# A change to a kernel

A Trainium2 kernel in Tile for eight cores. Each change is traced through the code before it is run; then its result is given, and at the end why.

## The inputs

From the reference program:

~~~python
kernel_name = 'mk_cond_resid_d1_seqx_r2_372cbf'
_drawn_inputs = setup_float32
def setup_float32(seed: int=0):
    np.random.seed(seed)
    _w = jnp.asarray
    def _rec_inputs():
        import jax
        import jax.numpy as jnp
        _rk = jax.random.key(0)
        x = -0.0003929 + 0.9999 * jax.random.normal(jax.random.fold_in(_rk, 1), (128, 128, 512), jnp.float32)
        _lenS = 128 - jax.random.randint(jax.random.fold_in(_rk, 7), (128,), 0, max(1, 128 // 4) + 1, jnp.int32)
        _lenS2 = 128 - jax.random.randint(jax.random.fold_in(_rk, 8), (128,), 0, max(1, 128 // 4) + 1, jnp.int32)
        cond_1024 = 0.00782532 + 1.00527 * jax.random.normal(jax.random.fold_in(_rk, 11), (128, 512), jnp.float32)
        return (x, cond_1024)
    x, cond_1024 = _rec_inputs()
    def _L0_cond_setup():
        import jax, jax.numpy as jnp
        import numpy as np
        EPS = 1e-08
        key = jax.random.key(0)
        ks = jax.random.split(key, 8)
        B, S, D, H = (8, 1024, 512, 512)
        scale = 1.0 / np.sqrt(D)
        return {'input_seq': jax.random.normal(ks[0], (B, S, D), dtype=jnp.float32), 'initial_hidden': jax.random.normal(ks[1], (B, H), dtype=jnp.float32), 'W_f': jax.random.normal(ks[2], (H, D), dtype=jnp.float32) * scale, 'b_f': jnp.zeros((H,), dtype=jnp.float32), 'W_i': jax.random.normal(ks[3], (H, D), dtype=jnp.float32) * scale, 'b_i': jnp.zeros((H,), dtype=jnp.float32), 'W_h': jax.random.normal(ks[4], (H, D), dtype=jnp.float32) * scale, 'b_h': jnp.zeros((H,), dtype=jnp.float32)}
    _L0_cond_all = _L0_cond_setup()
    _L0_cond_in = {k: v for k, v in _L0_cond_all.items() if k in ('W_f', 'b_f', 'W_i', 'b_i', 'W_h', 'b_h')}
    del _L0_cond_all
    return {'x': x, 'cond_1024': cond_1024, 'L0_cond_W_f': _L0_cond_in['W_f'], 'L0_cond_b_f': _L0_cond_in['b_f'], 'L0_cond_W_i': _L0_cond_in['W_i'], 'L0_cond_b_i': _L0_cond_in['b_i'], 'L0_cond_W_h': _L0_cond_in['W_h'], 'L0_cond_b_h': _L0_cond_in['b_h']}
def setup_float32(seed=0):
    import zlib
    import numpy as np
    out = dict(_drawn_inputs(seed))
    spreads = {'L0_cond_b_f': (0.0, 2.0), 'L0_cond_b_i': (0.0, 2.0), 'L0_cond_b_h': (0.0, 2.0)}
    factors = {'L0_cond_W_f': 3.734, 'L0_cond_W_i': 3.713}
    for name, (base, spread) in spreads.items():
        noise = np.random.default_rng([zlib.crc32(name.encode()), seed]).standard_normal(out[name].shape)
        drawn = base * np.exp(spread * noise) if base else spread * noise
        out[name] = jnp.asarray(drawn.astype(out[name].dtype))
    for name, factor in factors.items():
        out[name] = (out[name] * factor).astype(out[name].dtype)
    return out
def setup_inputs():
    return {k: jnp.asarray(v).astype(jnp.bfloat16) for k, v in setup_float32(0).items()}
~~~

## The kernel

This version passes the check below.

~~~python
import math
from concourse import mybir, bass, replica_groups as rg
from concourse.masks import make_identity, make_upper_triangular, make_lower_triangular
f32 = mybir.dt.float32
bf = mybir.dt.bfloat16
ALU = mybir.AluOpType
AF = mybir.ActivationFunctionType
ET = mybir.EngineType
EPS = 1e-8
K60 = 2.0 ** -60
CLAMP = 1e22
NBATCH = 16
CHUNKS = [
    [(0, 0, 256), (1, 0, 256), (0, 256, 512), (1, 256, 512)],
    [(2, 0, 512)],
    [(3, 0, 512)],
    [(4, 0, 512)],
    [(5, 0, 512)],
    [(6, 0, 512)],
    [(7, 0, 512)],
    [(8, 0, 512)],
    [(9, 0, 512)],
    [(10, 0, 512)],
    [(11, 0, 512)],
    [(12, 0, 512)],
    [(13, 0, 256)],
    [(13, 256, 512)],
    [(14, 0, 256)],
    [(14, 256, 512)],
    [(15, 0, 256)],
    [(15, 256, 384), (15, 384, 512)],
]
UNITS = [u for c in CHUNKS for u in c]
NU = len(UNITS)
NC = len(CHUNKS)
CHUNK_OF = {u: (c, i) for c, us in enumerate(CHUNKS) for i, u in enumerate(us)}
SEP = {c for c, us in enumerate(CHUNKS) if len(us) > 1 and us[0][0] == us[-1][0]}
SPLIT = list(range(NC - 2, NC))
NSEND = NC + sum(len(CHUNKS[c]) - 1 for c in SEP)
def chunk_shape(c):
    us = CHUNKS[c]
    return us[-1][0] - us[0][0] + 1, us[-1][2] - us[0][1]
ON_DVE = {('ux', 0), ('lr', 1), ('qr', 2), ('ux', 2), ('qr', 3), ('ux', 4), ('lr', 6), ('lr', 7), ('ux', 8), ('ux', 9), ('lr', 10), ('qr', 13), ('lr', 14), ('qr', 17), ('lr', 18), ('qr', 18), ('lr', 19), ('qr', 19), ('ux', 19), ('ux', 20), ('lr', 21), ('qr', 21), ('ux', 21)}
ON_POOL = {('B', 0), ('B', 3), ('B', 6), ('V', 7), ('B', 7), ('B', 8), ('V', 9), ('B', 10), ('V', 11), ('B', 11), ('V', 13), ('V', 15), ('V', 16), ('V', 17), ('V', 18), ('V', 19), ('B', 19), ('V', 20)}
UX_PE = [13, 14, 16, 17, 18]
OUT_ACT = [13, 14, 16, 17, 18]
V_ACT = [1, 3, 4, 5, 8]
LEAD = [0, 1, 2, 3, 4, 5, 6, 7, 8, 9, 10, 11, 12, 13, 14, 15, 16, 17, 17, 19, 19, 21]
ORDER_HEAD = """
i.0 bias.0 f.1 exp.0 i.1 cl.0 bias.1 V.0 f.2 exp.1 B.0 i.2 cl.1 bias.2 E.0 V.1 f.3 N.0 B.1 h.0 ln.0 E.1 h.1 q.0 r.0 lr.0 i.3 N.1 exp.2 q.1 h.2 qr.0
ln.1 cl.2 h.3 V.2 q.2 r.1 bias.3 B.2 lr.1 bias.4 qr.1 exp.3 E.2 f.4 N.2 cl.3 ln.2 q.3 S3.0 i.4 V.3 lr.2 ex.0 r.2 B.3 zu.0 S3.1 exp.4 h.4 qr.2 ux.0 E.3
ex.1 N.3 C.0 bias.5 cl.4 ln.3 zu.1 S3.2 f.5 q.4 V.4 ux.1 r.3 out.0 lr.3 ex.2 B.4 C.1 i.5 qr.3 out.1 zu.2 E.4 S3.3 exp.5 C.2 h.5
"""
ORDER = """
ux.2 N.4 ex.3 cl.5 bias.6 ln.4 out.2 f.6 zu.3 q.5 ux.3 V.5 C.3 lr.4 i.6 r.4 B.5 out.3 E.5 h.6 send.0 exp.6 qr.4 N.5 S3.4 cl.6 ln.5 bias.7 V.6 q.6 f.7
B.6 ex.4 i.7 lr.5 r.5 E.6 zu.4 h.7 exp.7 qr.5 N.6 ux.4 S3.5 ln.6 cl.7 bias.8 q.7 V.7 C.4 ex.5 f.8 lr.6 B.7 out.4 r.6 S3.6 zu.5 send.1 i.8 qr.6 ex.6 E.7
N.7 h.8 ux.5 exp.8 zu.6 C.5 ln.7 cl.8 ux.6 C.6 bias.9 out.5 f.9 V.8 q.8 send.2 r.7 lr.7 B.8 i.9 out.6 qr.7 E.8 h.9 exp.9 N.8 send.3 S3.7 cl.9 ln.8
bias.10 q.9 V.9 f.10 ex.7 B.9 lr.8 E.9 i.10 r.8 zu.7 qr.8 N.9 S3.8 exp.10 h.10 ux.7 ex.8 cl.10 bias.11 V.10 q.10 C.7 ln.9 B.10 f.11 zu.8 out.7 r.9 lr.9
C.8 i.11 ux.8 E.10 send.4 out.8 S3.9 qr.9 exp.11 h.11 N.10 ex.9 send.5 cl.11 bias.12 V.11 q.11 f.12 ln.10 zu.9 B.11 ux.9 i.12 r.10 lr.10 qr.10 E.11 C.9
exp.12 h.12 out.9 N.11 send.6 S3.10 cl.12 ln.11 bias.13 q.12 f.13 V.12 ex.10 lr.11 B.12 i.13 E.12 r.11 zu.10 h.13 qr.11 exp.13 N.12 S3.11 ln.12 ux.10
cl.13 bias.14 q.13 C.10 ex.11 f.14 V.13 out.10 lr.12 B.13 r.12 zu.11 i.14 E.13 send.7 ux.11 C.11 exp.14 N.13 h.14 qr.12 out.11 ln.13 bias.15 S3.12
cl.14 Cx.13 send.8 V.14 ex.12 f.15 q.14 lr.13 B.14 i.15 r.13 zu.12 h.15 exp.15 E.14 S3.13 ux.12 qr.13 bias.16 ex.13 C.12 N.14 f.16 out.12 ln.14 i.16
zu.13 h.16 send.9 cl.15 exp.16 Cx.14 lr.14 C.13 V.15 r.14 q.15 S3.14 out.13 B.15 qr.14 cl.16 bias.17 E.15 ex.14 f.17 N.15 send.10 q.16 i.17 ln.15 V.16
zu.14 h.17 exp.17 B.16 lr.15 C.14 E.16 r.15 cl.17 f.18 qr.15 N.16 out.14 i.18 ln.16 V.17 q.17 Cx.16 send.11 B.17 S3.15 exp.18 h.18 lr.16 E.17 ex.15
cl.18 bias.19 N.17 r.16 V.18 f.19 zu.15 ln.17 qr.16 B.18 S3.16 E.18 C.15 i.19 r.17 ux.15 q.18 ex.16 N.18 h.19 lr.17 out.15 exp.19 zu.16 Cx.17 ln.18
send.12 S3.17 cl.19 qr.17 C.16 V.19 ex.17 f.20 q.19 i.20 B.19 lr.18 r.18 h.20 zu.17 out.16 S3.18 exp.20 E.19 Cx.18 send.13 C.17 ex.18 qr.18 bias.21
N.19 f.21 out.17 cl.20 zu.18 ln.19 i.21 V.20 h.21 q.20 send.14 B.20 C.18 exp.21 lr.19 r.19 E.20 out.18 S3.19 cl.21 N.20 send.15 V.21 ex.19 qr.19 B.21
q.21 ln.20 E.21 zu.19 r.20 lr.20 N.21 C.19 ux.19 ln.21 qr.20 S3.20 out.19 ex.20 lr.21 send.16 r.21 zu.20 S3.21 qr.21 ux.20 ex.21 C.20 out.20 zu.21
pre.20 ux.21 C.21 out.21 send.17
"""
def input_shard_spec():
    ax = ("core_a", "core_b", "hbm")
    return {"x": (ax, None, None), "cond_1024": (ax, None)}
def kernel(tc, ins, outs):
    nc = tc.nc
    x, h0 = ins["x"], ins["cond_1024"]
    W = [ins["L0_cond_W_f"], ins["L0_cond_W_i"], ins["L0_cond_W_h"]]
    Bv = [ins["L0_cond_b_f"], ins["L0_cond_b_i"], ins["L0_cond_b_h"]]
    out = outs[0]
    out_r = out.rearrange("(r b) s d -> s r b d", r=8)
    pe, act, dve, pool = nc.tensor, nc.scalar, nc.vector, nc.gpsimd
    act.preload_act_table_set("natural_log_exp_and_others")
    with tc.tile_pool(name="const", bufs=1) as cp, tc.tile_pool(name="work", bufs=2) as wp, tc.tile_pool(
        name="ps", bufs=1, space=bass.MemoryType.PSUM
    ) as pp:
        recv = [cp.tile([128, 7, *chunk_shape(c)], bf, name=f"recv{c}") for c in range(NC)]
        WT = [cp.tile([128, 4, 512], bf, name=f"WT{g}") for g in range(3)]
        ident = cp.tile([128, 128], bf, name="ident")
        up = cp.tile([128, 128], bf, name="up")
        lo = cp.tile([128, 128], bf, name="lo")
        kb = cp.tile([128, 1], f32, name="kb")
        kr = cp.tile([128, 1], f32, name="kr")
        kb1 = cp.tile([128, 1], f32, name="kb1")
        kb2 = cp.tile([128, 1], f32, name="kb2")
        ones = cp.tile([128, 128], bf, name="ones")
        bias = cp.tile([128, 512], bf, name="bias")
        xs, qhs = {}, {}
        def load_x(b, eng=nc.sync):
            t = wp.tile([128, 512], bf, name="xt", bufs=8)
            eng.dma_start(out=t[:], in_=x[b])
            xs[b] = t
        def load_h(b):
            t = wp.tile([128, 1024], bf, name="qh", bufs=6)
            nc.sync.dma_start(out=t[:, 512:1024], in_=h0[b, :].partition_broadcast(128))
            qhs[b] = t
        T = {}
        def fi_dst(i, g):
            lead = LEAD[i]
            if g == 2:
                n = UNITS[i][0] if i < 4 else lead
                c0 = 0 if i < 4 else UNITS[lead][1]
                return T["cd", n][:, UNITS[i][1] - c0 : UNITS[i][2] - c0]
            c0 = UNITS[lead][1]
            cs = slice(UNITS[i][1] - c0, UNITS[i][2] - c0)
            return T["fi", lead][g][:, cs] if i == 2 else T["fi", lead][:, g, cs]
        def wt_(name, i, shape, dt, bufs):
            pad = [128, 2, 512] if len(shape) == 3 else [128, 512]
            T[name, i] = wp.tile(shape, dt, name=name, padded_shape=pad, bufs=bufs)
            return T[name, i]
        def x_T(b, n):
            t = cp.tile([128, 4, 128 * n], bf, name=f"xT{b}")
            for k in range(n):
                T["xT", b + k] = t[:, :, 128 * k : 128 * k + 128]
                T["xTo", b + k] = t[:].rearrange("p k s -> p (k s)")[:, 512 * k : 512 * k + 512].rearrange("p (o h) -> p o h", o=1)
            return t
        def load_xT(b):
            nc.sync.dma_start_transpose(out=x_T(b, 2)[:], in_=x[b : b + 2].rearrange("b s d -> (b s) d"))
        def e_T(b):
            tp = T["xtp", b] = pp.tile([128, 4, 128], bf, name="C", padded_shape=[128, 8, 128], bufs=2)
            for k in range(4):
                pe.transpose(tp[:, k], xs[b][:, 128 * k : 128 * k + 128], ident[:])
        def e_ev(b):
            act.copy(x_T(b, 1)[:], T["xtp", b][:])
        def e_alloc(i, gs=(0, 2)):
            if 0 in gs:
                if i == 2:
                    T["fi", i] = [pp.tile([128, 512], f32, name="C", bufs=2) for _ in range(2)]
                else:
                    T["fi", i] = pp.tile([128, 2, 512], f32, name="ps" if i in (0, 3) else "fi")
            if 2 in gs:
                T["cd", i] = pp.tile([128, 512], f32, name="cd", bufs=2)
        def bias_mm(dst, g, lo_, hi_, start, shared=False):
            pe.matmul(dst, lhsT=ones[32 * g : 32 * g + 1, :], rhs=bias[32 * g : 32 * g + 1, lo_:hi_], start=start, stop=shared or not start, skip_group_check=shared, tile_position=(32 * g, 0))
        def e_bias(i):
            b, lo_, hi_ = UNITS[i]
            if i > 3:
                hi_ = max(UNITS[j][2] for j in range(NU) if LEAD[j] == i)
                e_alloc(i)
                for g in range(2):
                    bias_mm(T["fi", i][:, g, 0 : hi_ - lo_], g, lo_, hi_, True, LEAD.count(i) > 1)
                bias_mm(T["cd", i][:, 0 : hi_ - lo_], 2, lo_, hi_, True, LEAD.count(i) > 1)
                return
            for g in range(2):
                bias_mm(fi_dst(i, g), g, lo_, hi_, False)
            if i < 2:
                e_alloc(i, (2,))
                bias_mm(T["cd", i][:], 2, 0, 512, True, True)
        def e_gate(i, g):
            b, lo_, hi_ = UNITS[i]
            first = i < 4 and g < 2
            shared = g == 2 if i < 4 else LEAD.count(LEAD[i]) > 1
            for k in range(4):
                pe.matmul(fi_dst(i, g), lhsT=T["xT", b][:, k], rhs=WT[g][:, k, lo_:hi_], start=first and k == 0, stop=not first and k == 3, skip_group_check=shared)
        def width(i):
            return UNITS[i][2] - UNITS[i][1]
        def e_exp(i):
            w = width(i)
            ac = wt_("ac", i, [128, 2, w], bf, 2)
            if i == 2:
                for g in range(2):
                    act.activation(ac[:, g], T["fi", i][g][:, 0:w], AF.Exp, scale=-1.0)
            else:
                c0 = UNITS[i][1] - UNITS[LEAD[i]][1]
                act.activation(ac[:], T["fi", LEAD[i]][:, :, c0 : c0 + w], AF.Exp, scale=-1.0)
        def e_cl(i):
            ac = T["ac", i]
            dve.tensor_scalar(ac[:], ac[:], CLAMP, None, ALU.min)
        def e_V(i):
            v = wt_("v", i, [128, width(i)], bf, 2)
            if i in V_ACT:
                act.activation(v[:], T["ac", i][:, 0], AF.Copy, bias=1.0, scale=EPS)
                return
            (pool if ("V", i) in ON_POOL else dve).tensor_scalar(v[:], T["ac", i][:, 0], EPS, 1.0, ALU.mult, ALU.add)
        def e_B(i):
            B = wt_("B", i, [128, width(i)], bf, 2)
            (pool if ("B", i) in ON_POOL else dve).tensor_tensor(B[:], T["ac", i][:, 1], T["v", i][:], ALU.mult)
        def e_E(i):
            ne = wt_("ne", i, [128, 2, width(i)], f32, 2)
            if ("E", i) in ON_POOL:
                pool.tensor_tensor(ne[:, 1], T["ac", i][:, 0], T["B", i][:], ALU.add)
                return
            dve.scalar_tensor_tensor(ne[:, 1], T["ac", i][:, 0], 1.0, T["B", i][:], ALU.add, ALU.add)
        def e_N(i):
            ne = T["ne", i]
            dve.scalar_tensor_tensor(ne[:, 0], ne[:, 1], EPS, T["ac", i][:, 1], ALU.mult, ALU.add)
        def e_q(i):
            w = width(i)
            q = wt_("q", i, [128, w], bf, 2)
            dve.scalar_tensor_tensor(q[:], T["ac", i][:, 0], 1.0, fi_dst(i, 2), ALU.add, ALU.mult)
        def e_ln(i):
            lt = wt_("lt", i, [128, 2, width(i)], f32, 2)
            if ("E", i) in ON_POOL:
                act.activation(lt[:, 1], T["ne", i][:, 1], AF.Ln, bias=kb2[:, 0:1], scale=K60)
                act.activation(lt[:, 0], T["ne", i][:, 0], AF.Ln, bias=kb1[:, 0:1], scale=K60)
                return
            act.activation(lt[:], T["ne", i][:], AF.Ln, bias=kb[:, 0:1], scale=K60)
        def e_r(i):
            r = wt_("r", i, [128, width(i)], bf, 2)
            act.activation(r[:], T["lt", i][:, 1], AF.Exp, bias=kr[:, 0:1], scale=-1.0)
        def eng_of(name, i):
            return dve if (name, i) in ON_DVE else pool
        def e_lr(i):
            l = wt_("lr", i, [128, width(i)], bf, 2)
            eng_of("lr", i).tensor_tensor(l[:], T["lt", i][:, 0], T["lt", i][:, 1], ALU.subtract)
        def e_qr(i):
            b, lo_, hi_ = UNITS[i]
            eng_of("qr", i).tensor_tensor(qhs[b][:, lo_:hi_], T["q", i][:], T["r", i][:], ALU.mult)
        def e_S3(i):
            w = width(i)
            ps = T["ps", i] = pp.tile([128, 2, 512], f32, name="ps")
            pe.matmul(ps[:, 0, 0:w], lhsT=lo[:], rhs=T["lr", i][:], start=True, stop=True)
            pe.matmul(ps[:, 1, 0:w], lhsT=up[:], rhs=T["lr", i][:], start=True, stop=True)
        def e_ex(i):
            w = width(i)
            ex = wt_("ex", i, [128, 2, w], bf, 2)
            act.activation(ex[:], T["ps", i][:, :, 0:w], AF.Exp)
        def e_zu(i):
            b, lo_, hi_ = UNITS[i]
            t = wt_("zu", i, [128, 2, width(i)], bf, 2)
            qh = qhs[b][:].rearrange("p (t h) -> p t h", t=2)[:, :, lo_:hi_]
            dve.tensor_tensor(t[:], T["ex", i][:], qh, ALU.mult)
        def e_ux(i):
            b, lo_, hi_ = UNITS[i]
            y = wt_("ux", i, [128, width(i)], bf, 2)
            eng_of("ux", i).tensor_tensor(y[:], T["zu", i][:, 1], xs[b][:, lo_:hi_], ALU.add)
        def e_Cx(i):
            b, lo_, hi_ = UNITS[i]
            C = T["C", i] = pp.tile([128, 512], f32, name="C", bufs=2)
            pe.matmul(C[:, 0 : width(i)], lhsT=ident[:], rhs=xs[b][:, lo_:hi_], start=True, stop=False)
        def e_C(i):
            w = width(i)
            if i in UX_PE:
                C = T["C", i]
                pe.matmul(C[:, 0:w], lhsT=up[:], rhs=T["zu", i][:, 0], start=False, stop=False)
                pe.matmul(C[:, 0:w], lhsT=ident[:], rhs=T["zu", i][:, 1], start=False, stop=True)
                return
            C = T["C", i] = pp.tile([128, 512], f32, name="C", bufs=2)
            pe.matmul(C[:, 0:w], lhsT=up[:], rhs=T["zu", i][:, 0], start=True, stop=True)
        def e_out(i):
            w = width(i)
            c, k = CHUNK_OF[UNITS[i]]
            b, lo_, hi_ = UNITS[i]
            c0 = lo_ - CHUNKS[c][0][1]
            if c in SEP:
                os_[c, c0] = wp.tile([128, 1, w], bf, name=f"os{i}", bufs=1)
                dst = os_[c, c0][:, 0]
            else:
                if c not in os_ and width(i) == 512 and len(CHUNKS[c]) == 1:
                    os_[c] = T["xTo", b]
                if c not in os_:
                    os_[c] = wp.tile([128, *chunk_shape(c)], bf, name=f"ot{c}", bufs=1)
                dst = os_[c][:, b - CHUNKS[c][0][0], c0 : c0 + w]
            if i not in UX_PE:
                dve.tensor_tensor(dst, T["C", i][:, 0:w], T["ux", i][:], ALU.add)
            elif i in OUT_ACT:
                act.copy(dst, T["C", i][:, 0:w])
            else:
                dve.tensor_copy(dst, T["C", i][:, 0:w])
        os_ = {}
        tps = {}
        def load_wT(g, hf):
            nc.sync.dma_start_transpose(out=WT[g][:, :, 256 * hf : 256 * hf + 256], in_=W[g][256 * hf : 256 * hf + 256])
        def load_b(g):
            pool.dma_start(out=bias[32 * g : 32 * g + 1, :], in_=Bv[g].rearrange("(o h) -> o h", o=1))
        def dummies(n):
            for k in range(n):
                pe.matmul(warm[:, 0, 0:128], lhsT=ones[:], rhs=ones[:], start=True, stop=True)
        def e_f(i):
            if 0 < i < 4:
                e_alloc(i, (0,))
            e_gate(i, 0)
        fns = dict(T=e_T, ev=e_ev, bias=e_bias, f=e_f, i=lambda i: e_gate(i, 1), h=lambda i: e_gate(i, 2), exp=e_exp, cl=e_cl, V=e_V, B=e_B, E=e_E, N=e_N, q=e_q, ln=e_ln, r=e_r, lr=e_lr, qr=e_qr, S3=e_S3, ex=e_ex, zu=e_zu, ux=e_ux, C=e_C, Cx=e_Cx, out=e_out)
        def emit(order):
            for w in order.split():
                name, i = w.split(".")
                i = int(i)
                if name == "f" and UNITS[i][1] == 0:
                    b = UNITS[i][0]
                    if b + 4 < NBATCH and b > 3:
                        load_x(b + 4)
                    if b + 3 < NBATCH and b > 2:
                        load_h(b + 3)
                fns[name](i)
        with tc.manual_schedule(engines={ET.PE, ET.DVE, ET.Activation, ET.SP, ET.Pool}):
            load_x(0)
            load_x(1, pool)
            for hf in range(2):
                for g in range(2):
                    load_wT(g, hf)
            for hf in range(2):
                load_wT(2, hf)
            for v in "t2 h0 t4 h1 t6 t8 t10 h2 x2 t12 t14 h3 x3 h4 x4 h5 x5 x6 x7".split():
                dict(t=load_xT, h=load_h, x=load_x)[v[0]](int(v[1:]))
            make_identity(nc, ident[:])
            for g in range(3):
                load_b(g)
            make_upper_triangular(nc, up[:])
            make_lower_triangular(nc, lo[:])
            dve.memset(ones[:], 1.0)
            dve.memset(kb[:], K60)
            dve.memset(kb1[:], K60 * (1.0 + EPS))
            dve.memset(kb2[:], 2.0 * K60)
            dve.memset(kr[:], -60.0 * math.log(2.0))
            warm = pp.tile([128, 2, 512], f32, name="fi")
            dummies(20)
            e_T(0)
            e_ev(0)
            dummies(5)
            e_alloc(0, (0,))
            e_gate(0, 0)
            e_T(1)
            e_ev(1)
            emit(ORDER_HEAD)
            pool.memset(recv[0][:, 0, 0, 0:1], 0.0)
        with tc.collective(replica_groups=[list(range(8))], shared_outs=[r[:] for r in recv], sems=NC + 1 + len(SPLIT)) as cc:
            def exchange(c, part=None):
                us = CHUNKS[c]
                h_lo, h_hi = us[0][1], us[-1][2]
                nb = chunk_shape(c)[0]
                last = c == NC - 1
                if c in SEP:
                    cs = slice(UNITS[part][1] - h_lo, UNITS[part][2] - h_lo)
                    final = UNITS[part] == us[-1]
                else:
                    cs, final = slice(0, h_hi - h_lo), True
                pieces = len(us) if c in SEP else 1
                if last:
                    u = UNITS[part] if c in SEP else (us[0][0], h_lo, h_hi)
                    o = os_[c, u[1] - h_lo] if c in SEP else os_[c]
                    act.dma_start(out=out_r[:, 0, u[0] : u[0] + nb, u[1] : u[2]], in_=o[:])
                for arm in tc.SwitchCoreId([ET.Pool, ET.SP] if final else [ET.Pool], n=128):
                    rank = arm.logical % 8
                    base = arm.logical - rank
                    dstc = rg.logical_to_physical_core_id(base, 0)
                    masks = [rg.get_dma_mask_from_physical(rg.logical_to_physical_core_id(base + r, 0), dstc) for r in range(8)]
                    sems = [cc.sems[NC + 1 + SPLIT.index(c)] if c in SPLIT and r >= 4 else cc.sems[c] for r in range(8)]
                    if rank != 0:
                        a = rg.CoreAddress.from_physical(dstc)
                        cc.remote_dma(recv[c][:, rank - 1, :, cs], os_[c, cs.start][:] if c in SEP else os_[c][:], remote_sem=sems[rank], local_sem=cc.sems[NC], pid=a.pnc, routing_id=a.rid, dma_engine_mask=masks[rank])
                        if last and final:
                            cc.wait_inc(cc.sems[NC], NSEND * bin(masks[rank]).count("1"), acquire_for_writing=[o[:] for o in os_.values()], block_collective=True)
                    elif final:
                        if c == 0:
                            cc.wait_entry_barrier(synchronizes=[])
                        b0 = us[0][0]
                        for r0, r1 in ((1, 4), (4, 8)) if c in SPLIT else ((1, 8),):
                            cc.wait_inc(sems[r0], pieces * sum(bin(m).count("1") for m in masks[r0:r1]), acquire=[recv[c][:, r0 - 1 : r1 - 1]])
                            for i in range(nb):
                                nc.sync.dma_start(out=out_r[:, r0:r1, b0 + i, h_lo:h_hi], in_=recv[c][:, r0 - 1 : r1 - 1, i])
                            if r0 == 1 and not last:
                                for u in us if c in SEP else us[:1]:
                                    hs = slice(u[1], u[2]) if c in SEP else slice(h_lo, h_hi)
                                    o = os_[c, u[1] - h_lo] if c in SEP else os_[c]
                                    nc.sync.dma_start(out=out_r[:, 0, b0 : b0 + nb, hs], in_=o[:])
            fns["send"] = lambda c: exchange(c, NU - 1)
            fns["pre"] = lambda i: exchange(CHUNK_OF[UNITS[i]][0], i)
            with tc.manual_schedule(engines={ET.PE, ET.DVE, ET.Activation, ET.Pool}):
                emit(ORDER)
~~~

## The check

Each version is built for the chip and then run in the instruction-level simulator with its race detector on. The run must end, and the outputs must be finite and agree with the reference within bounds. A version can fail by a data race, a semaphore race, a deadlock, NaN or inf, wrong values, a read of memory that it has not written, or a refusal by the build. The simulator fills memory that was never written with NaN and refuses most reads of bytes that still belong to an earlier tile. Tile gives a tile its slot at its first write; tiles of one tag take their slots in the order in which the code first writes them, while other ready work may be reordered; a deadlock over slots is found when the kernel is built.

## Change 1, to the kernel above

~~~diff
--- before.py
+++ after.py
@@ -22,7 +22,8 @@
     [(9, 0, 512)],
     [(10, 0, 512)],
     [(11, 0, 512)],
-    [(12, 0, 512)],
+    [(12, 0, 256)],
+    [(12, 256, 512)],
     [(13, 0, 256)],
     [(13, 256, 512)],
     [(14, 0, 256)],
@@ -35,38 +36,39 @@
 NC = len(CHUNKS)
 CHUNK_OF = {u: (c, i) for c, us in enumerate(CHUNKS) for i, u in enumerate(us)}
 SEP = {c for c, us in enumerate(CHUNKS) if len(us) > 1 and us[0][0] == us[-1][0]}
-SPLIT = list(range(NC - 2, NC))
+SPLIT = list(range(NC - 3, NC))
 NSEND = NC + sum(len(CHUNKS[c]) - 1 for c in SEP)
 def chunk_shape(c):
     us = CHUNKS[c]
     return us[-1][0] - us[0][0] + 1, us[-1][2] - us[0][1]
-ON_DVE = {('ux', 0), ('lr', 1), ('qr', 2), ('ux', 2), ('qr', 3), ('ux', 4), ('lr', 6), ('lr', 7), ('ux', 8), ('ux', 9), ('lr', 10), ('qr', 13), ('lr', 14), ('qr', 17), ('lr', 18), ('qr', 18), ('lr', 19), ('qr', 19), ('ux', 19), ('ux', 20), ('lr', 21), ('qr', 21), ('ux', 21)}
-ON_POOL = {('B', 0), ('B', 3), ('B', 6), ('V', 7), ('B', 7), ('B', 8), ('V', 9), ('B', 10), ('V', 11), ('B', 11), ('V', 13), ('V', 15), ('V', 16), ('V', 17), ('V', 18), ('V', 19), ('B', 19), ('V', 20)}
-UX_PE = [13, 14, 16, 17, 18]
-OUT_ACT = [13, 14, 16, 17, 18]
-V_ACT = [1, 3, 4, 5, 8]
-LEAD = [0, 1, 2, 3, 4, 5, 6, 7, 8, 9, 10, 11, 12, 13, 14, 15, 16, 17, 17, 19, 19, 21]
+ON_DVE = {('lr', 0), ('qr', 0), ('ux', 0), ('qr', 1), ('qr', 2), ('ux', 2), ('lr', 3), ('ux', 3), ('ux', 4), ('lr', 5), ('ux', 5), ('ux', 7), ('lr', 8), ('qr', 9), ('lr', 10), ('qr', 10), ('ux', 10), ('ux', 12), ('qr', 13), ('lr', 15), ('ux', 15), ('lr', 17), ('lr', 20), ('qr', 20), ('lr', 21), ('ux', 21), ('lr', 22), ('qr', 22)}
+ON_POOL = {('E', 2), ('E', 3), ('V', 4), ('B', 5), ('V', 6), ('E', 6), ('E', 9), ('V', 11), ('B', 11), ('E', 11), ('V', 12), ('B', 12), ('V', 14), ('B', 14), ('V', 16), ('B', 16), ('V', 18), ('B', 18), ('V', 21), ('B', 21), ('E', 22)}
+UX_PE = [13, 14, 16, 17, 19, 20, 22]
+OUT_ACT = [13, 16, 19]
+V_ACT = [1, 2, 3, 7, 8, 19, 22]
+LEAD = [0, 1, 2, 3, 4, 5, 6, 7, 8, 9, 10, 11, 12, 13, 14, 15, 16, 16, 18, 18, 20, 21, 22]
 ORDER_HEAD = """
-i.0 bias.0 f.1 exp.0 i.1 cl.0 bias.1 V.0 f.2 exp.1 B.0 i.2 cl.1 bias.2 E.0 V.1 f.3 N.0 B.1 h.0 ln.0 E.1 h.1 q.0 r.0 lr.0 i.3 N.1 exp.2 q.1 h.2 qr.0
-ln.1 cl.2 h.3 V.2 q.2 r.1 bias.3 B.2 lr.1 bias.4 qr.1 exp.3 E.2 f.4 N.2 cl.3 ln.2 q.3 S3.0 i.4 V.3 lr.2 ex.0 r.2 B.3 zu.0 S3.1 exp.4 h.4 qr.2 ux.0 E.3
-ex.1 N.3 C.0 bias.5 cl.4 ln.3 zu.1 S3.2 f.5 q.4 V.4 ux.1 r.3 out.0 lr.3 ex.2 B.4 C.1 i.5 qr.3 out.1 zu.2 E.4 S3.3 exp.5 C.2 h.5
+i.0 bias.0 f.1 exp.0 i.1 cl.0 bias.1 V.0 f.2 exp.1 B.0 E.0 i.2 cl.1 bias.2 N.0 f.3 V.1 ln.0 B.1 h.0 E.1 r.0 lr.0 h.1 q.0 i.3 N.1 exp.2 q.1 h.2 ln.1
+qr.0 cl.2 h.3 q.2 V.2 lr.1 bias.3 r.1 bias.4 B.2 exp.3 qr.1 f.4 E.2 cl.3 q.3 V.3 N.2 S3.0 i.4 B.3 ln.2 E.3 ex.0 h.4 lr.2 N.3 exp.4 zu.0 ux.0 C.0 S3.1
+r.2 out.0 bias.5 ln.3 cl.4 f.5 qr.2 V.4 q.4 ex.1 r.3 B.4 i.5 lr.3 qr.3 zu.1 E.4 S3.2 ux.1 exp.5 C.1 h.5 N.4
 """
 ORDER = """
-ux.2 N.4 ex.3 cl.5 bias.6 ln.4 out.2 f.6 zu.3 q.5 ux.3 V.5 C.3 lr.4 i.6 r.4 B.5 out.3 E.5 h.6 send.0 exp.6 qr.4 N.5 S3.4 cl.6 ln.5 bias.7 V.6 q.6 f.7
-B.6 ex.4 i.7 lr.5 r.5 E.6 zu.4 h.7 exp.7 qr.5 N.6 ux.4 S3.5 ln.6 cl.7 bias.8 q.7 V.7 C.4 ex.5 f.8 lr.6 B.7 out.4 r.6 S3.6 zu.5 send.1 i.8 qr.6 ex.6 E.7
-N.7 h.8 ux.5 exp.8 zu.6 C.5 ln.7 cl.8 ux.6 C.6 bias.9 out.5 f.9 V.8 q.8 send.2 r.7 lr.7 B.8 i.9 out.6 qr.7 E.8 h.9 exp.9 N.8 send.3 S3.7 cl.9 ln.8
-bias.10 q.9 V.9 f.10 ex.7 B.9 lr.8 E.9 i.10 r.8 zu.7 qr.8 N.9 S3.8 exp.10 h.10 ux.7 ex.8 cl.10 bias.11 V.10 q.10 C.7 ln.9 B.10 f.11 zu.8 out.7 r.9 lr.9
-C.8 i.11 ux.8 E.10 send.4 out.8 S3.9 qr.9 exp.11 h.11 N.10 ex.9 send.5 cl.11 bias.12 V.11 q.11 f.12 ln.10 zu.9 B.11 ux.9 i.12 r.10 lr.10 qr.10 E.11 C.9
-exp.12 h.12 out.9 N.11 send.6 S3.10 cl.12 ln.11 bias.13 q.12 f.13 V.12 ex.10 lr.11 B.12 i.13 E.12 r.11 zu.10 h.13 qr.11 exp.13 N.12 S3.11 ln.12 ux.10
-cl.13 bias.14 q.13 C.10 ex.11 f.14 V.13 out.10 lr.12 B.13 r.12 zu.11 i.14 E.13 send.7 ux.11 C.11 exp.14 N.13 h.14 qr.12 out.11 ln.13 bias.15 S3.12
-cl.14 Cx.13 send.8 V.14 ex.12 f.15 q.14 lr.13 B.14 i.15 r.13 zu.12 h.15 exp.15 E.14 S3.13 ux.12 qr.13 bias.16 ex.13 C.12 N.14 f.16 out.12 ln.14 i.16
-zu.13 h.16 send.9 cl.15 exp.16 Cx.14 lr.14 C.13 V.15 r.14 q.15 S3.14 out.13 B.15 qr.14 cl.16 bias.17 E.15 ex.14 f.17 N.15 send.10 q.16 i.17 ln.15 V.16
-zu.14 h.17 exp.17 B.16 lr.15 C.14 E.16 r.15 cl.17 f.18 qr.15 N.16 out.14 i.18 ln.16 V.17 q.17 Cx.16 send.11 B.17 S3.15 exp.18 h.18 lr.16 E.17 ex.15
-cl.18 bias.19 N.17 r.16 V.18 f.19 zu.15 ln.17 qr.16 B.18 S3.16 E.18 C.15 i.19 r.17 ux.15 q.18 ex.16 N.18 h.19 lr.17 out.15 exp.19 zu.16 Cx.17 ln.18
-send.12 S3.17 cl.19 qr.17 C.16 V.19 ex.17 f.20 q.19 i.20 B.19 lr.18 r.18 h.20 zu.17 out.16 S3.18 exp.20 E.19 Cx.18 send.13 C.17 ex.18 qr.18 bias.21
-N.19 f.21 out.17 cl.20 zu.18 ln.19 i.21 V.20 h.21 q.20 send.14 B.20 C.18 exp.21 lr.19 r.19 E.20 out.18 S3.19 cl.21 N.20 send.15 V.21 ex.19 qr.19 B.21
-q.21 ln.20 E.21 zu.19 r.20 lr.20 N.21 C.19 ux.19 ln.21 qr.20 S3.20 out.19 ex.20 lr.21 send.16 r.21 zu.20 S3.21 qr.21 ux.20 ex.21 C.20 out.20 zu.21
-pre.20 ux.21 C.21 out.21 send.17
+ex.2 cl.5 bias.6 ln.4 out.1 S3.3 q.5 f.6 V.5 ex.3 zu.2 lr.4 r.4 ux.2 C.2 i.6 zu.3 out.2 B.5 ux.3 S3.4 exp.6 C.3 h.6 qr.4 E.5 ex.4 out.3 N.5 bias.7
+send.0 f.7 zu.4 ln.5 cl.6 C.4 ux.4 V.6 i.7 q.6 r.5 B.6 qr.5 lr.5 h.7 exp.7 out.4 E.6 S3.5 cl.7 bias.8 q.7 V.7 f.8 send.1 ex.5 N.6 B.7 i.8 ln.6 zu.5 E.7
+C.5 exp.8 h.8 ux.5 lr.6 N.7 r.6 out.5 bias.9 ln.7 f.9 qr.6 cl.8 V.8 S3.6 send.2 q.8 r.7 lr.7 i.9 B.8 ex.6 E.8 qr.7 h.9 exp.9 zu.6 N.8 S3.7 ux.6 cl.9
+C.6 ln.8 bias.10 V.9 q.9 f.10 ex.7 B.9 lr.8 E.9 i.10 r.8 out.6 zu.7 S3.8 send.3 exp.10 qr.8 N.9 h.10 ex.8 ux.7 cl.10 C.7 bias.11 q.10 ln.9 f.11 V.10
+out.7 B.10 r.9 i.11 lr.9 zu.8 E.10 C.8 send.4 exp.11 h.11 qr.9 ux.8 N.10 S3.9 cl.11 ln.10 out.8 bias.12 V.11 f.12 q.11 send.5 ex.9 B.11 lr.10 i.12 r.10
+zu.9 E.11 qr.10 S3.10 exp.12 C.9 ux.9 h.12 N.11 ex.10 cl.12 bias.13 V.12 out.9 ln.11 f.13 q.12 B.12 zu.10 r.11 i.13 send.6 E.12 lr.11 ux.10 C.10 exp.13
+h.13 N.12 qr.11 out.10 ln.12 S3.11 cl.13 bias.14 send.7 V.13 f.14 ex.11 q.13 lr.12 i.14 B.13 r.12 zu.11 h.14 exp.14 qr.12 S3.12 E.13 C.11 cl.14 ex.12
+bias.15 N.13 f.15 ux.11 q.14 ln.13 i.15 zu.12 V.14 h.15 out.11 B.14 exp.15 C.12 ux.12 Cx.13 r.13 send.8 cl.15 bias.16 E.14 lr.13 f.16 V.15 N.14 out.12
+i.16 ln.14 B.15 S3.13 send.9 qr.13 exp.16 lr.14 Cx.14 E.15 h.16 r.14 q.15 ex.13 qr.14 f.17 N.15 cl.16 i.17 q.16 V.16 ln.15 zu.13 S3.14 B.16 h.17 exp.17
+lr.15 r.15 C.13 E.16 ex.14 qr.15 cl.17 bias.18 N.16 out.13 S3.15 V.17 zu.14 f.18 ln.16 send.10 q.17 B.17 C.14 ex.15 lr.16 i.18 E.17 r.16 out.14 h.18
+N.17 exp.18 qr.16 zu.15 S3.16 ln.17 Cx.16 send.11 cl.18 f.19 ux.15 V.18 q.18 ex.16 C.15 i.19 lr.17 B.18 r.17 out.15 S3.17 zu.16 qr.17 exp.19 h.19 E.18
+ex.17 C.16 send.12 cl.19 N.18 Cx.17 V.19 bias.20 q.19 f.20 out.16 B.19 ln.18 zu.17 send.13 i.20 E.19 r.18 lr.18 C.17 N.19 exp.20 h.20 out.17 qr.18
+ln.19 S3.18 cl.20 Cx.19 V.20 bias.21 send.14 ex.18 q.20 f.21 lr.19 B.20 i.21 r.19 zu.18 h.21 exp.21 qr.19 E.20 S3.19 C.18 cl.21 bias.22 N.20 ex.19
+ux.18 f.22 q.21 ln.20 i.22 zu.19 V.21 h.22 out.18 B.21 exp.22 C.19 lr.20 r.20 Cx.20 send.15 E.21 out.19 S3.20 cl.22 N.21 V.22 send.16 qr.20 ex.20 B.22
+q.22 E.22 ln.21 zu.20 N.22 r.21 C.20 lr.21 ln.22 qr.21 S3.21 out.20 ex.21 lr.22 Cx.22 send.17 r.22 zu.21 S3.22 qr.22 ux.21 C.21 ex.22 out.21 zu.22
+pre.21 C.22 out.22 send.18
 """
 def input_shard_spec():
     ax = ("core_a", "core_b", "hbm")
@@ -257,6 +259,8 @@
             else:
                 if c not in os_ and width(i) == 512 and len(CHUNKS[c]) == 1:
                     os_[c] = T["xTo", b]
+                if c not in os_ and w == 256 and len(CHUNKS[c]) == 1 and halves:
+                    os_[c] = halves.pop(0)
                 if c not in os_:
                     os_[c] = wp.tile([128, *chunk_shape(c)], bf, name=f"ot{c}", bufs=1)
                 dst = os_[c][:, b - CHUNKS[c][0][0], c0 : c0 + w]
@@ -267,6 +271,7 @@
             else:
                 dve.tensor_copy(dst, T["C", i][:, 0:w])
         os_ = {}
+        halves = []
         tps = {}
         def load_wT(g, hf):
             nc.sync.dma_start_transpose(out=WT[g][:, :, 256 * hf : 256 * hf + 256], in_=W[g][256 * hf : 256 * hf + 256])
@@ -321,6 +326,7 @@
             e_T(1)
             e_ev(1)
             emit(ORDER_HEAD)
+            halves += [T["xTo", b][:, :, 256 * k : 256 * k + 256] for b in range(2) for k in range(2)]
             pool.memset(recv[0][:, 0, 0, 0:1], 0.0)
         with tc.collective(replica_groups=[list(range(8))], shared_outs=[r[:] for r in recv], sems=NC + 1 + len(SPLIT)) as cc:
             def exchange(c, part=None):
~~~

### Trace

1. The hunks, in order.
   - CHUNKS: batch 12 becomes two 256-column chunks, so NU goes 22→23 and NC 18→19, and `recv` gains a tile.
   - SPLIT covers three chunks, which raises the `sems` count.
   - ON_DVE, ON_POOL, UX_PE, OUT_ACT, V_ACT and LEAD are re-drawn. `E` moves to Pool for five units for the first time.
   - ORDER_HEAD and ORDER are re-drawn. They touch PSUM tags ps, fi, cd, C and every two-slot work tag.
   - `e_out`: a 256-wide single-unit chunk takes its output buffer from `halves`.
   - `halves = []` is added, then filled with four [128,1,256] views of xT0 and xT1 after ORDER_HEAD.

2. Unit numbers. Units 0-3 are chunk 0 and units 4-13 are batches 2-11. Units 14,15 are batch 12, 16,17 batch 13, 18,19 batch 14, and 20,21,22 batch 15. LEAD has 23 entries, with 17→16 and 19→18. Bias words above 3 must exist exactly for the leads: ORDER has bias.14, 15, 16, 18, 20, 21, 22 and no bias.17 or bias.19. For lead 16, `hi_` is 512 and one start=True bias matmul clears each bank before f.16 and f.17 accumulate with start=False. Consistent.

3. Semaphores. `sems=NC + 1 + len(SPLIT)` is 19+1+3 = 23. Arrivals use 0-18, local completions use 19, and SPLIT chunks 16, 17, 18 use 20-22. Chunk 18 is the only SEP chunk, so NSEND = 20. ORDER contains send.0 to send.18 plus pre.21, which makes 20 remote sends. The receiver multiplies by `pieces` = 2 only for chunk 18. Chunk 16 splits ranks 1-3 and 4-7 identically at sender (`r >= 4`) and receiver (`(1, 4), (4, 8)`). Counts agree.

4. Does each send follow its output? send.0 follows out.0 to out.3. send.10 follows out.13, send.11 follows out.14, send.12 follows out.15, send.16 follows out.19, send.17 follows out.20, pre.21 follows out.21, and send.18 follows out.22. `exchange(c, NU - 1)` passes part 22, the last unit of chunk 18, so `final` is true there. No missing `os_` key.

5. PSUM. The tags are ps (2 banks), fi (2), cd (2×1) and C (2×1), eight in all as before.
   - fi has one slot: bias.14 follows exp.13, bias.15 follows exp.14, bias.16 follows exp.15, bias.18 follows exp.17, bias.20 follows exp.19, bias.21 follows exp.20, bias.22 follows exp.21.
   - cd: bias.16 needs q.14, bias.18 needs q.15, bias.20 needs q.16 and q.17, bias.21 needs q.19, bias.22 needs q.20. All are emitted earlier.
   - ps: S3.0 follows exp.3 (unit 3 uses ps), and S3.(i+1) follows ex.i throughout, for example ex.21 before S3.22.

6. Could the early `Cx` words lock the two C slots? The UX_PE units 13, 14, 16, 17, 19, 20, 22 each have a Cx word, and ux exists only for the others. Cx.13 follows out.11, Cx.14 follows out.12, Cx.16 follows out.13, and C.15 follows out.14. Cx.17 comes before out.16 but after out.15, so one slot is free. Even if it took Cx.16's slot, C.16 is already ahead of it on PE, and out.16 on ACT needs nothing later from PE. Cx.19 follows out.17, Cx.20 follows out.18, and Cx.22 follows out.20. No cycle.

7. Work tags hold two slots, so the reuse at i+2 must not wait in a ring.
   - ac: exp.4 follows N.2 and q.2, exp.8 follows N.6, exp.16 follows N.14 and q.14, exp.22 follows N.20 and q.20.
   - ne: E.2 follows ln.0, E.11 follows ln.9, E.22 follows ln.20.
   - lt: ln.4 follows r.2 and lr.2; ln.22 follows lr.20 and r.20.
   - lr: lr.3 follows S3.1; lr.22 follows S3.20.
   - q and r: q.2 follows qr.0, q.8 follows qr.6, q.22 follows qr.20.
   - zu: zu.15 follows C.13; zu.22 follows C.20.
   
   Within a unit every writer precedes its reader: for unit 22, V, B, E, N, ln, lr, r, S3, qr, ex, zu, C, out in that sequence. These close by emission order.

8. Is `E` on Pool right? `pool.tensor_tensor(ne[:, 1], T["ac", i][:, 0], T["B", i][:], ALU.add)` leaves out the 1. The denominator is then Ln(K60·ne1 + 2·K60), and kb2 is set to 2·K60. The numerator `ne[:,1]*EPS + ac` is short by EPS, which `kb1` = K60(1+EPS) restores up to rounding. Both constants are memset before the order starts. The operands are SBUF tiles, so Pool's lack of a PSUM port does not matter. The largest B is about 1e22·1e14 = 1e36, which is finite in bf16. Algebra matches the other branch.

9. `halves`. x_T(0,1) and x_T(1,1) make `xTo` a [128,1,512] view, so the four pieces are [128,1,256]. Chunk 0's outputs in the head never reach the new branch, since `len(CHUNKS[c]) == 1` is false. Units 14-17 pop the four, and 18, 19, 20 then find the list empty and take `wp` tiles. `dst` is `[:, 0, 0:256]`, and recv's [128,1,256] agrees with the send.

10. Do old readers still need xT0 or xT1? Their last reader is h.3, in ORDER_HEAD, far ahead of out.14, and Tile orders the WAR. Does out.15 overwrite bytes still being sent for chunk 11? The views cover columns 0-255 and 256-511 of xT0: disjoint bytes. The final `acquire_for_writing` covers every view in `os_`.

11. Paired xT tiles mix two batches, so `xTo` of an even batch overlaps weights input of the odd one. out.4 follows h.5, out.6 follows h.7, out.8 follows h.9, out.10 follows h.11, out.12 follows h.13. Batch 12 no longer uses its `xTo`. Nothing is overwritten early.

12. Space in bytes per partition: recv 114688, WT 12288, masks and ones 1024, bias 1024, xT 16384, xt 8192, qh 12288, other two-slot tags 40960, small scalars about 160 if padded. That is 207008. The outputs were 2048+2560+512 = 5120 and are now 2048+1536+512 = 4096. The total is about 211104 against about 208 KiB, smaller than before.

13. Loads. f.14 is the only batch-12 word with column 0, so load_h(15) runs once. Its qh slot waits for batch 9's zu.11; SP is outside the manual engines, and zu.11 does not need that load. Closed.

14. Weighing: no fault was found. The riskiest new access is out.14 to out.17 writing into xT0 and xT1, closed by h.3 being emitted in ORDER_HEAD and by the disjoint 256-column slices. The remaining doubt is slot order across the long re-drawn lists. The forecast is that the version passes.

Verdict before the run: it passes the check (chance of passing: 88 in 100).

### Result

The version passed the check.

## Why change 1 passed

A near version read memory that it had not written, or went out of bounds:

~~~text
concourse.bass_interp.WorkerFailure: Worker process crashed during simulation: 1 (exit code 1)
Worker 1 raised RuntimeError: Attempt to read data for sbuf tensor ot0_411 (id: 93) accessed memory that's partially uninitialized
~~~

From that version to this one (the hunks that bear on the fault; one other is left out):

~~~diff
--- before.py
+++ after.py
@@ -51,9 +51,9 @@
 i.0 bias.0 f.1 exp.0 i.1 cl.0 bias.1 V.0 f.2 exp.1 B.0 E.0 i.2 cl.1 bias.2 N.0 f.3 V.1 ln.0 B.1 h.0 E.1 r.0 lr.0 h.1 q.0 i.3 N.1 exp.2 q.1 h.2 ln.1
 qr.0 cl.2 h.3 q.2 V.2 lr.1 bias.3 r.1 bias.4 B.2 exp.3 qr.1 f.4 E.2 cl.3 q.3 V.3 N.2 S3.0 i.4 B.3 ln.2 E.3 ex.0 h.4 lr.2 N.3 exp.4 zu.0 ux.0 C.0 S3.1
-r.2 out.0 bias.5 ln.3 cl.4 f.5 qr.2 V.4 q.4 ex.1 lr.3 r.3 B.4 i.5 zu.1 qr.3 E.4 S3.2 ux.1 exp.5 C.1 N.4 h.5
+r.2 out.0 bias.5 ln.3 cl.4 f.5 qr.2 V.4 q.4 ex.1 r.3 B.4 i.5 lr.3 qr.3 zu.1 E.4 S3.2 ux.1 exp.5 C.1 h.5 N.4
 """
 ORDER = """
-out.1 ln.4 cl.5 bias.6 q.5 f.6 ex.2 lr.4 V.5 r.4 zu.2 S3.3 ux.2 i.6 qr.4 ex.3 B.5 zu.3 S3.4 exp.6 ux.3 E.5 C.2 C.3 h.6 out.3 ex.4 N.5 send.0 bias.7
-out.2 ln.5 f.7 zu.4 cl.6 ux.4 r.5 C.4 V.6 q.6 i.7 qr.5 B.6 lr.5 h.7 exp.7 E.6 out.4 S3.5 cl.7 bias.8 send.1 N.6 V.7 f.8 ex.5 q.7 B.7 i.8 ln.6 zu.5 E.7
+ex.2 cl.5 bias.6 ln.4 out.1 S3.3 q.5 f.6 V.5 ex.3 zu.2 lr.4 r.4 ux.2 C.2 i.6 zu.3 out.2 B.5 ux.3 S3.4 exp.6 C.3 h.6 qr.4 E.5 ex.4 out.3 N.5 bias.7
+send.0 f.7 zu.4 ln.5 cl.6 C.4 ux.4 V.6 i.7 q.6 r.5 B.6 qr.5 lr.5 h.7 exp.7 out.4 E.6 S3.5 cl.7 bias.8 q.7 V.7 f.8 send.1 ex.5 N.6 B.7 i.8 ln.6 zu.5 E.7
 C.5 exp.8 h.8 ux.5 lr.6 N.7 r.6 out.5 bias.9 ln.7 f.9 qr.6 cl.8 V.8 S3.6 send.2 q.8 r.7 lr.7 i.9 B.8 ex.6 E.8 qr.7 h.9 exp.9 zu.6 N.8 S3.7 ux.6 cl.9
 C.6 ln.8 bias.10 V.9 q.9 f.10 ex.7 B.9 lr.8 E.9 i.10 r.8 out.6 zu.7 S3.8 send.3 exp.10 qr.8 N.9 h.10 ex.8 ux.7 cl.10 C.7 bias.11 q.10 ln.9 f.11 V.10
~~~

The break in the near version is a send whose output buffer is not yet complete. Chunk 0 is four units in one tile, `ot0`, of shape [128,2,512]; `e_out` fills it in four pieces, and `exchange(0)` reads all of it through `os_[c][:]`. Tile orders a read behind the writes traced before it, so `send.0` must come after out.0, out.1, out.2 and out.3.

This version has out.0 in ORDER_HEAD. Its ORDER then reads `ln.4 out.1`, `zu.3 out.2`, `ex.4 out.3 N.5 bias.7` and `send.0 f.7`, so all four pieces are written first.

The near version had `out.3 ex.4 N.5 send.0 bias.7` and only then `out.2 ln.5`. Unit 2 is `(0, 256, 512)`, so a quarter of the tile, batch 0 columns 256-511, was still unwritten when the send read it. The message fits: worker 1 read `ot0_411` while it was "partially uninitialized". The message does not name the columns; the word order does. The rule comes from the code's word order together with the message.

The other chunks hold too. Each single-unit chunk's send follows its own out, pre.21 follows out.21, and send.18 follows out.22. The four `halves` are not read between h.3 and the outs that write them.

On a chip. No chip run of this version is shown, and a pass in the simulator leaves that open.

The trace in hindsight. The forecast was right. Step 4 decided it: `send.0 follows out.0 to out.3` is exactly the relation that the near version broke. Step 1 is false where it says "`E` moves to Pool for five units": ON_POOL lists E for 2, 3, 6, 9, 11 and 22, which is six. Nothing later used that count. Step 12's figure of about 160 bytes for the small scalars is 32 too high: the four tiles kb, kr, kb1 and kb2, padded to 32 bytes each, make 128, and the space still fits. The pass settles step 14's doubt about slot order in the re-drawn lists, as far as the build and the simulator go. No step rested on left-out lines.

To carry over. When an emission list is re-drawn, check for each send that every unit whose output it reads has its out word earlier in the list, above all for a chunk whose units share one tile.
